# A change to a kernel

A Trainium2 kernel in raw Bass. Each change is traced through the code before it is run; then its result is given, and at the end why.

## The inputs

From the reference program:

~~~python
kernel_name = 'mk_macaron_d1_jaxref_r8_41ccc1'
~~~

The reference program's inputs, by name, type and shape:

~~~text
L0_attn_x: float32 [1, 2048, 128]
L0_attn_W_kv: float32 [128, 32]
L0_attn_g_kv: float32 [32]
L0_attn_W_kdec: float32 [32, 128]
L0_attn_W_vdec: float32 [32, 128]
L0_attn_W_q: float32 [128, 64]
L0_attn_W_qdec: float32 [64, 128]
L0_attn_W_krope: float32 [128, 512]
L0_attn_W_qrope: float32 [64, 512]
L0_attn_W_o: float32 [128, 128]
L0_ffn_Wqkv: float32 [6, 128, 3072]
L0_ffn_q_scale: float32 [6, 64]
L0_ffn_k_scale: float32 [6, 64]
L0_ffn_Wo: float32 [6, 1024, 128]
L0_ffn_ln_g: float32 [6, 128]
L0_ffn_ln_b: float32 [6, 128]
L0_ffn_W1: float32 [6, 128, 682]
L0_ffn_b1: float32 [6, 682]
L0_ffn_W2: float32 [6, 341, 128]
L0_ffn_b2: float32 [6, 128]
~~~

## The kernel

This version passes the check below. Parts that the changes do not touch are left out, as marked.

~~~python
from contextlib import ExitStack
import numpy as np
import concourse.bass as bass
from concourse import mybir
class NormBuffers:
    def __init__(self, M, V, src, xc, sq, ve, rs, dg):
        self.M, self.V, self.src, self.xc, self.sq, self.ve, self.rs, self.dg = M, V, src, xc, sq, ve, rs, dg
ALU = mybir.AluOpType
ACT = mybir.ActivationFunctionType
F32 = mybir.dt.float32
BF16 = mybir.dt.bfloat16
X = mybir.AxisListType.X
P = 128
T = 2048
TILES = T // P
DEPTH = 6
HEADS = 16
DH = 64
WIN = 32
HU = 4
UT = HEADS // HU
UNITS = TILES * UT
KEYS = P + WIN
INNER = 341
CH = [(0, 128), (128, 128), (256, 85)]
G = 4
GT = T // G
NEG = -1.0e30
LN_EPS = 1e-5
QR, KR, CD, RD = 64, 32, 8, 32
# ... lines 31 to 43 stand in the diff
    " wl_in wl_zero wl_slots lat_ready lat_sq lat_q lat_ms lat_mse lat_pow lat_diag lat_rs lat_spread lat_kv v_mm v_copied"
    " a_ready b_ready ra_ready rb_ready rope_ready"
    " q_roped sel_ready sc_ready row_max row_top row_neg row_exp ptl_ready ptl_even ptl_odd pv_part ol_copied ol_summed"
    " ol_rec ol_normed"
    " lo_tr lo_copied lo_mm lo_added"
)
def tables():
    f = np.float32
    half = np.arange(0, DH, 2, dtype=f)
    inv = (f(1.0) / (f(10000.0) ** (half / f(DH)))).astype(f)
# ... lines 54 to 56 left out
    base = ((half + f(0.4 * DH)) / f(1.4 * DH)).astype(f)
    base = np.concatenate([base, base])
    local = (np.arange(T) % P - P // 2) / (WIN // 2)
    grow = base[None, :].astype(np.float64) ** local[:, None]
    cos, sin = np.cos(fr), np.sin(fr)
    sgn = np.concatenate([-np.ones(DH // 2), np.ones(DH // 2)])
    wc = np.stack([cos * grow, cos / grow], 1)
    ws = np.stack([sin * sgn * grow, sin * sgn / grow], 1)
    wc = wc.reshape(TILES, P, 2, DH).transpose(1, 0, 2, 3)
    ws = ws.reshape(TILES, P, 2, DH).transpose(1, 0, 2, 3)
    carry = (base.astype(np.float64) ** (P / (WIN // 2)))
    carry = np.concatenate([carry, carry])[:, None]
    i, j = np.arange(P)[:, None], np.arange(P)[None, :]
    main = np.where((j <= i) & (j >= i - WIN), 0.0, NEG)
    js = np.arange(WIN)[None, :]
    side = np.where((i < WIN) & (js >= i), 0.0, NEG)
    wmask = np.stack([np.concatenate([main, np.full((P, WIN), NEG)], 1),
# ... lines 74 to 84 left out
    out = dict(ident=np.eye(P), wc=wc, ws=ws, carry=carry, wmask=wmask, causal=causal, ac=ac, as_=as_)
    return {k: np.ascontiguousarray(v, dtype=f) for k, v in out.items()}
def macaron_kernel(nc, i, c, out):
    with ExitStack() as ctx:
        def sb(name, shape, dt=F32):
            return ctx.enter_context(nc.sbuf_tensor(name, shape, dt))
        z = {n: ctx.enter_context(nc.semaphore(n)) for n in SEMAPHORES.split()}
        x_res = sb("x_res", [P, T])
        x_a = sb("x_a", [P, 1 + T + P])
        x_b = sb("x_b", [P, 1 + T])
        ident = sb("ident", [P, P])
        ident_h = sb("ident_h", [P, P], BF16)
        wmask = sb("wmask", [P, 2, KEYS], BF16)
# ... lines 98 to 101 left out
        neg_half = sb("neg_half", [P, 2 * HU])
# ... lines 103 to 105 left out
        load_input(nc, z, c, x_dram, x_res, x_a, x_b, ident, ident_h, wmask, causal, carry_f, mean_w, ones_w, neg_half, zeros)
        outer_norm(nc, z, "na", 0, x_res, x_a, ident, mean_w, ones_w, neg_half)
        window_stack(nc, z, i, c, 0, G, x_a, x_b, ident, ident_h, wmask, carry_f, mean_w, ones_w, neg_half, zeros)
        mix(nc, z, 0, x_res, x_a)
        n1 = G + DEPTH * G
        outer_norm(nc, z, "nb", n1, x_res, x_a, ident, mean_w, ones_w, neg_half)
        latent_attention(nc, z, i, c, x_res, x_a, x_b, ident, ident_h, causal, ones_w, neg_half, zeros)
        outer_norm(nc, z, "nc", n1 + G, x_res, x_a, ident, mean_w, ones_w, neg_half)
        window_stack(nc, z, i, c, 1, n1 + 2 * G, x_a, x_b, ident, ident_h, wmask, carry_f, mean_w, ones_w, neg_half, zeros)
        mix(nc, z, 1, x_res, x_a)
        store_output(nc, z, out_dram, x_res, ident)
def load_input(nc, z, c, x_dram, x_res, x_a, x_b, ident, ident_h, wmask, causal, carry_f, mean_w, ones_w, neg_half, zeros):
    with ExitStack() as st:
        x_tok = st.enter_context(nc.sbuf_tensor("x_tok", [P, TILES, P], F32))
        wmask_f = st.enter_context(nc.sbuf_tensor("wmask_f", [P, 2, KEYS], F32))
# ... lines 121 to 124 left out
        def _(sp):
            sp.dma_start(ident[:, :], c["ident"]).then_inc(z["const_in"], 16)
# ... lines 127 to 132 left out
        def _(pool):
            nc.gpsimd.memset(mean_w[:, :], 1.0 / P).then_inc(z["consts_ready"], 1)
            nc.gpsimd.memset(neg_half[:, :], -0.5).then_inc(z["x_a_ready"], 1)
            nc.gpsimd.memset(ones_w[:, :], 1.0).then_inc(z["consts_ready"], 1)
            nc.gpsimd.memset(zeros[:, :], 0.0).then_inc(z["consts_ready"], 1)
            nc.gpsimd.memset(x_a[:, :], 0.0).then_inc(z["consts_ready"], 1)
            nc.gpsimd.memset(x_b[:, 0:1], 0.0).then_inc(z["consts_ready"], 1)
# ... lines 140 to 150 left out
        def _(dve):
            dve.wait_ge(z["const_in"], 64)
            nc.vector.tensor_copy(ident_h[:, :], ident[:, :]).then_inc(z["consts_ready"], 1)
            nc.vector.tensor_copy(wmask[:, :, :], wmask_f[:, :, :]).then_inc(z["consts_ready"], 1)
            nc.vector.tensor_copy(causal[:, :], causal_f[:, :]).then_inc(z["consts_ready"], 1)
# ... lines 156 to 167 left out
        mm = pe.matmul(b.V[:, m:m + 1], b.sq(n)[:, m * P:(m + 1) * P], mean_w[:, 0:1], start=True, stop=True)
# ... lines 169 to 172 left out
def norm_centre(nc, z, dve, b, q, n):
# ... lines 174 to 177 left out
    nc.vector.tensor_tensor(b.xc(n), b.src(n), b.M, ALU.subtract).then_inc(z["ln_centred"], 1)
# ... lines 179 to 183 left out
def norm_eps(nc, z, dve, b, q, n):
# ... lines 185 to 187 left out
    nc.vector.tensor_scalar(b.ve, b.V[:, 0:GT // P], LN_EPS, None, ALU.add).then_inc(z["vare_ready"], 1)
# ... lines 189 to 193 left out
def norm_diagonal(nc, z, dve, b, ident, q, n):
# ... lines 195 to 197 left out
    nc.vector.tensor_tensor(b.dg[:, :, :], ident[:, :].unsqueeze(1).to_broadcast([P, GT // P, P]),
                            b.rs.unsqueeze(2).to_broadcast([P, GT // P, P]), ALU.mult).then_inc(z["ln_diag"], 1)
def outer_norm(nc, z, tag, q0, x_res, x_a, ident, mean_w, ones_w, neg_half):
    with ExitStack() as st:
# ... lines 202 to 204 left out
        ps = st.enter_context(nc.psum_tensor(f"{tag}_ps", [P, 2, GT], F32))
# ... lines 206 to 211 left out
        def _(pe):
            pe.wait_ge(z["consts_ready"], 8)
# ... lines 214 to 228 left out
        def _(dve):
            for n in range(G + 1):
                if n < G:
                    norm_centre(nc, z, dve, b, q0 + n, n)
                if n >= 1:
                    m = n - 1
                    norm_eps(nc, z, dve, b, q0 + m, m)
                    norm_diagonal(nc, z, dve, b, ident, q0 + m, m)
                    dve.wait_ge(z["rstd_ready"], q0 + m + 1)
                    nc.vector.tensor_tensor(x_a[:, 1 + m * GT:1 + (m + 1) * GT], b.xc(m), b.V, ALU.mult).then_inc(z["ln_scaled"], 1)
def window_stack(nc, z, i, c, k, q0, x_a, x_b, ident, ident_h, wmask, carry_f, mean_w, ones_w, neg_half, zeros):
    with ExitStack() as st:
        def sb(name, shape, dt=F32):
            return st.enter_context(nc.sbuf_tensor(f"{name}_{k}", shape, dt))
        w_qkv = sb("w_qkv", [P, 3, HEADS * DH])
        w_o = sb("w_o", [P, HEADS * DH // P, P])
# ... lines 245 to 247 left out
        qk_sc = sb("qk_sc", [P, 2, DH])
        qk_sw = sb("qk_sw", [P, 2, DH])
        wcos = sb("wcos", [P, TILES + 1, 2, DH])
        wsin = sb("wsin", [P, TILES + 1, 2, DH])
        tab_c = sb("tab_c", [P, 2, 2, DH])
        tab_s = sb("tab_s", [P, 2, 2, DH])
        xs = sb("xs", [P, 2, P])
        QK = 2 * HU * DH
        sq = sb("sq", [P, 2, QK])
        ss = sb("ss", [P, 2, 2 * HU])
        ssm = sb("ssm", [P, 2, 2 * HU])
        inv = sb("inv", [P, 2, 2 * HU])
        qn = sb("qn", [P, 2, QK])
        t1 = sb("t1", [P, 2, QK])
        t2 = sb("t2", [P, 2, QK])
        rot = sb("rot", [P, 4, QK])
# ... lines 264 to 278 stand in the diff
        fdg = sb("fdg", [P, GT // P, P])
        fsc = sb("fsc", [P, GT])
        hm = sb("hm", [P, 4, GT])
        ps = st.enter_context(nc.psum_tensor(f"ps_{k}", [P, 8, 512], F32))
        fb = NormBuffers(
            M=ps[:, 0, :], V=ps[:, 1, :], src=lambda n: f2["src"][:, n % 2, :],
            xc=lambda n: f2["xc"][:, n % 2, :], sq=lambda n: f2["sq"][:, n % 2, :],
            ve=fsmall[:, 0, :], rs=fsmall[:, 1, :], dg=fdg)
        L0 = k * DEPTH
        side = ps[:, 6, 256:256 + HU * WIN]
        heads_qk = lambda t: t.rearrange("p (q h d) -> p q h d", q=2, h=HU)
        scores = ps[:, 2:4, 0:2 * KEYS].rearrange("p b (r j) -> p b r j", r=2)
        by_bank = lambda t: t.rearrange("p (r b) j -> p b r j", b=2)
        def slots(eng, slot):
            for s in range(8):
                slot(s, 0, "first")
            with eng.Fori(1, TILES // 2) as pair:
                for s in range(8):
                    slot(s, pair, "steady")
            for s in range(8):
                slot(s, TILES // 2, "last")
        def clock(L, s, pair, part):
            def live(lag):
                return {"first": s >= lag, "steady": True, "last": s < lag}[part]
            def had(lag, back):
                return part != "first" or s - lag - back >= 0
            def done(lag, back=0):
                return (L + L0) * UNITS + pair * 8 + (s - lag - back + 1)
            return live, had, done
        def tile_no(L, s, pair):
            return (L + L0) * (TILES + 1) + pair * 2 + (s // UT + 1)
        def tiles_out(L, s, pair):
            return (L + L0) * TILES + pair * 2 + (s - LAG_Y - (UT - 1)) // UT + 1
        block = st.enter_context(nc.Block())
        @block.sync
        def _(sp):
            sp.dma_start(wcos[:, 0:TILES], c["wc"]).then_inc(z["const_in"], 16)
            sp.dma_start(wsin[:, 0:TILES], c["ws"]).then_inc(z["const_in"], 16)
            hf = DH // 2
            def attention_weights(L):
                sp.dma_start(w_qkv[:, :, :], i["L0_ffn_Wqkv"][bass.ds(L, 1)].rearrange("a p (t n) -> p (a t) n", t=3)).then_inc(z["wa_in"], 16)
                sp.dma_start(w_o[:, :, :], i["L0_ffn_Wo"][bass.ds(L, 1)].rearrange("a (c p) n -> p (a c) n", p=P)).then_inc(z["wa_in"], 16)
            def attention_scales(L):
                for q, name in enumerate(("L0_ffn_q_scale", "L0_ffn_k_scale")):
                    row = i[name][bass.ds(L, 1)]
                    sp.dma_start(qk_sc[:, q, :], row.to_broadcast([P, DH])).then_inc(z["wa_in"], 16)
                    sp.dma_start(qk_sw[:, q, 0:hf], row[:, hf:DH].to_broadcast([P, hf])).then_inc(z["wa_in"], 16)
                    sp.dma_start(qk_sw[:, q, hf:DH], row[:, 0:hf].to_broadcast([P, hf])).then_inc(z["wa_in"], 16)
            def feed_forward_weights(L):
                sp.dma_start(w_1[:, :], i["L0_ffn_W1"][bass.ds(L, 1)].rearrange("a p n -> p (a n)")).then_inc(z["wf_in"], 16)
                whole = 2 * P
                sp.dma_start(w_2[:, 0:2, :], i["L0_ffn_W2"][bass.ds(L, 1), 0:whole].rearrange("a (c p) n -> p (a c) n", p=P)).then_inc(z["wf_in"], 16)
                sp.dma_start(w_2[0:INNER - whole, 2, :], i["L0_ffn_W2"][bass.ds(L, 1), whole:INNER].rearrange("a p n -> p (a n)")).then_inc(z["wf_in"], 16)
                with nc.allow_non_contiguous_dma(reason="vectors onto partitions"):
                    for q, name in enumerate(("L0_ffn_ln_g", "L0_ffn_ln_b", "L0_ffn_b2")):
                        sp.dma_start(vec[:, q:q + 1], i[name][bass.ds(L, 1)].rearrange("a p -> p a")).then_inc(z["wf_in"], 16)
                    for q in range(2):
                        for m, (lo, w) in enumerate(CH):
                            b1 = i["L0_ffn_b1"][bass.ds(L, 1), q * INNER + lo:q * INNER + lo + w]
# ... lines 338 to 340 left out
            feed_forward_weights(0)
            with sp.Fori(1, DEPTH) as L:
                sp.wait_ge(z["y_ready"], (L + L0) * TILES)
                attention_weights(L)
                sp.wait_ge(z["tab_ready"], (L + L0) * (2 * TILES + 2))
                attention_scales(L)
                sp.wait_ge(z["x_a_ready"], (L + L0) * G + 1)
# ... lines 348 to 359 stand in the diff
                    flat = lambda t: t[:, bass.ds(tile, 1)].rearrange("p a q d -> p (a q) d")
                    nc.gpsimd.tensor_tensor(tab_c[:, par], flat(wcos), qk_sc[:, :, :], ALU.mult).then_inc(z["tab_ready"], 1)
                    nc.gpsimd.tensor_tensor(tab_s[:, par], flat(wsin), qk_sw[:, :, :], ALU.mult).then_inc(z["tab_ready"], 1)
                pool.wait_ge(z["wa_in"], (L + L0 + 1) * WA)
# ... lines 364 to 370 stand in the diff
                                pool.wait_ge(z["t2_ready"], 2 * done(0, 2))
                            scaled_tables(pair * 2 + (par + 1), (par + 1) % 2)
                        pool.wait_ge(z["clamped"], done(0))
# ... lines 374 to 390 stand in the diff
                        nc.gpsimd.tensor_tensor(k_car[:, m % UT], qkt[:, m % 2, 2:4, P - WIN:P], carry_f[:, 0:1].unsqueeze(2).to_broadcast([P, 2, WIN]), ALU.mult).then_inc(z["k_carried"], 1)
                slots(pool, slot)
                for n in range(G):
# ... lines 394 to 400 stand in the diff
                def slot(s, pair, part):
                    live, had, done = clock(L, s, pair, part)
                    if live(0):
                        u = s % UT
                        pe.wait_ge(z["xs_ready"], 2 * tile_no(L, s, pair))
                        if had(0, 2):
                            pe.wait_ge(z["squared"], done(0, 2))
                            pe.wait_ge(z["normed"], done(0, 2))
# ... lines 409 to 429 stand in the diff
                        for b in range(2):
                            m = wmask[:, 0 if first else 1].unsqueeze(1).to_broadcast([P, 2, KEYS])
                            pe.matmul(scores[:, b], ident_h[:, :], m, start=True, stop=False, skip_group_check=True)
                            h0 = 64 * b
                            for r in range(2):
                                q = qkt[h0:h0 + 64, n % 2, r, :]
                                pe.matmul(scores[:, b, r, 0:P], q, qkt[h0:h0 + 64, n % 2, 2 + r, :],
                                          start=False, stop=False, skip_group_check=True)
                                mm = pe.matmul(scores[0:WIN, b, r, P:KEYS], q[:, 0:WIN], k_car[h0:h0 + 64, n % UT, r, :],
                                               start=False, stop=True, skip_group_check=True)
# ... lines 440 to 457 stand in the diff
                        if not live(LAG_V):
                            mm.then_inc(z["vs_ready"], 1)
                    if live(LAG_V):
                        n = (s - LAG_V) % 8
                        if had(LAG_V, 1) and not live(LAG_P):
                            pe.wait_ge(z["v_read"], done(LAG_V, 1))
                        mm = pe.matmul(ps[:, 6, 0:256], xs[:, n // UT, :], w_qkv[:, 2, (n % UT) * 256:(n % UT + 1) * 256],
                                       start=True, stop=True)
                        mm.then_inc(z["v_ready"], 1)
# ... lines 467 to 476 stand in the diff
                                           start=(m == 0), stop=(m == 2 * UT - 1))
                        mm.then_inc(z["y_ready"], 1)
                    if live(LAG_O):
                        n = (s - LAG_O) % 8
                        pe.wait_ge(z["pt_read"], done(LAG_O))
                        pe.wait_ge(z["v_read"], done(LAG_O))
# ... lines 483 to 510 stand in the diff
                pe.wait_ge(z["x_b_ready"], (g + 1) * TILES)
                q1 = q0 + L * G
                def mean(n):
                    pe.wait_ge(z["sh_lo"], g * G + (n + 1))
                    pe.wait_ge(z["sh_hi"], g * G + (n + 1))
                    norm_mean(nc, z, pe, fb, mean_w, q1 + n, n)
                def up(n, m):
# ... lines 518 to 550 left out
        def _(act):
            with act.Fori(0, DEPTH) as L:
                def slot(s, pair, part):
                    live, had, done = clock(L, s, pair, part)
                    if live(0):
                        act.wait_ge(z["qk_ready"], done(0))
                        if had(0, 2):
                            act.wait_ge(z["summed"], done(0, 2))
                        nc.scalar.activation(sq[:, s % 2], ps[:, s % 2, :], ACT.Square).then_inc(z["squared"], 1)
                    if live(LAG_T):
                        n = (s - LAG_T) % 8
                        act.wait_ge(z["tr_ready"], done(LAG_T))
# ... lines 563 to 597 stand in the diff
                        act.wait_ge(z["v_read"], done(LAG_O))
                        nc.scalar.copy(v_car[P - WIN:P, n % UT], vt[P - WIN:P, n]).then_inc(z["v_carried"], 1)
                slots(act, slot)
                g = L + L0
                q1 = q0 + L * G
                def shift(n):
                    act.wait_ge(z["x_b_ready"], g * TILES + 4 * (n + 1))
                    if n >= 2:
                        act.wait_ge(z["ln_centred"], q1 + (n - 1))
                    nc.scalar.copy(f2["src"][0:64, n % 2, :], x_b[0:64, 1 + n * GT:1 + (n + 1) * GT]).then_inc(z["sh_lo"], 1)
                def gelu(n, m):
# ... lines 609 to 613 left out
                    nc.scalar.activation(f2["gl"][0:w, j % 2, :], ps[0:w, 4 + j % 2, :], ACT.Gelu,
                                         bias=vec[0:w, 6 + m:7 + m]).then_inc(z["gelu_ready"], 1)
# ... lines 616 to 622 left out
                        norm_square(nc, z, act, fb, q1 + n + 1, n + 1)
                    gelu(n, 1)
                    gelu(n, 2)
                    if n + 2 < G:
                        shift(n + 2)
        @block.vector
        def _(dve):
# ... lines 630 to 658 stand in the diff
                            dve.wait_ge(z["t1_ready"], done(0, 2))
                            dve.wait_ge(z["t2_ready"], 2 * done(0, 2))
                        ib = inv[:, s % 2].unsqueeze(2).to_broadcast([P, 2 * HU, DH])
                        nc.vector.tensor_tensor(qn[:, s % 2].rearrange("p (h d) -> p h d", d=DH),
                                                ps[:, s % 2].rearrange("p (h d) -> p h d", d=DH), ib, ALU.mult).then_inc(z["normed"], 1)
                    if live(0) and s % UT == 1:
                        if had(0, 2):
# ... lines 666 to 683 stand in the diff
                        cols = bass.ds(tile * P + 1, P)
                        nc.vector.tensor_tensor(x_b[:, cols], ps[:, 7, 384:512], x_a[:, cols], ALU.add).then_inc(z["x_b_ready"], 1)
                    if live(0):
                        par, hf = s // UT, DH // 2
                        dve.wait_ge(z["normed"], done(0))
                        dve.wait_ge(z["tab_ready"], 2 * tile_no(L, s, pair))
                        if had(0, 2):
                            dve.wait_ge(z["rotated"], done(0, 2))
                        a, b = heads_qk(t2[:, s % 2]), heads_qk(qn[:, s % 2])
                        for lo, hi in ((0, hf), (hf, 0)):
                            sn = tab_s[:, par, :, lo:lo + hf].unsqueeze(2).to_broadcast([P, 2, HU, hf])
                            nc.vector.tensor_tensor(a[:, :, :, lo:lo + hf], b[:, :, :, hi:hi + hf], sn, ALU.mult).then_inc(z["t2_ready"], 1)
                def shifted(tile, par):
                    nc.vector.tensor_copy(xs[0:64, par, :], x_a[0:64, bass.ds(tile * P + 1, P)]).then_inc(z["xs_ready"], 1)
                    nc.vector.tensor_copy(xs[64:P, par, :], x_a[64:P, bass.ds(tile * P, P)]).then_inc(z["xs_ready"], 1)
                dve.wait_ge(z["x_a_ready"], (L + L0) * G + 1)
# ... lines 700 to 702 left out
                g = L + L0
                q1 = q0 + L * G
                def affine(n):
# ... lines 706 to 708 left out
                    nc.vector.scalar_tensor_tensor(fsc[:, :], fb.xc(n), vec[:, 0:1], fb.V, ALU.mult, ALU.mult).then_inc(z["ln_scaled"], 1)
# ... lines 710 to 712 left out
                    nc.vector.tensor_scalar(f2["xn"][:, n % 2, :], fsc[:, :], vec[:, 1:2], None, ALU.add).then_inc(z["ln_ready"], 1)
                def prod(n, m):
# ... lines 715 to 719 left out
                    nc.vector.scalar_tensor_tensor(hm[0:w, j % 4, :], ps[0:w, 2 + j % 2, :], vec[0:w, 3 + m:4 + m],
                                                   f2["gl"][0:w, j % 2, :], ALU.add, ALU.mult).then_inc(z["prod_ready"], 1)
                def shift(n):
                    dve.wait_ge(z["x_b_ready"], g * TILES + 4 * (n + 1))
                    if n >= 2:
                        dve.wait_ge(z["ln_centred"], q1 + (n - 1))
                    nc.vector.tensor_copy(f2["src"][64:P, n % 2, :], x_b[64:P, n * GT:(n + 1) * GT]).then_inc(z["sh_hi"], 1)
# ... lines 727 to 731 left out
                norm_diagonal(nc, z, dve, fb, ident, q1, 0)
                affine(0)
                for n in range(G):
# ... lines 735 to 741 left out
                    if n + 1 < G:
                        norm_diagonal(nc, z, dve, fb, ident, q1 + n + 1, n + 1)
# ... lines 744 to 747 left out
                    cols = slice(1 + n * GT, 1 + (n + 1) * GT)
                    nc.vector.scalar_tensor_tensor(x_a[:, cols], ps[:, 6 + n % 2, :], vec[:, 2:3], x_b[:, cols],
                                                   ALU.add, ALU.add).then_inc(z["x_a_ready"], 1)
def copy_on_pool(nc, dst, src, zeros):
    return nc.gpsimd.tensor_tensor(dst, src, zeros, ALU.add)
def mix(nc, z, k, x_res, x_a):
    with nc.Block() as block:
        @block.vector
        def _(dve):
            nc.vector.scalar_tensor_tensor(x_res[:, :], x_a[:, 1:1 + T], 0.5, x_res[:, :], ALU.mult, ALU.add).then_inc(z["mixed"], 1)
def store_output(nc, z, out_dram, x_res, ident):
# ... lines 759 to 782 left out
def latent_attention(nc, z, i, c, x_res, x_a, x_b, ident, ident_h, causal, ones_w, neg_half, zeros):
    VW = CD + 1
    with ExitStack() as st:
        def sb(name, shape, dt=F32):
            return st.enter_context(nc.sbuf_tensor(name, shape, dt))
# ... lines 788 to 822 left out
        ps = st.enter_context(nc.psum_tensor("ps_l", [P, 8, 512], F32))
        scale = 1.0 / float(np.sqrt(np.float32(QD)))
# ... lines 825 to 865 left out
        def _(pool):
# ... lines 867 to 882 left out
            def pair_slots(pair, b):
# ... lines 884 to 887 left out
                for h in range(2):
                    nc.gpsimd.tensor_tensor(vp[:, b, h, :, 0:VW], vall[:, :, bass.ds(pair * 2 + h, 1), :].rearrange("p t a d -> p t (a d)"),
                                            zeros[:, 0:VW].unsqueeze(1).to_broadcast([P, TILES, VW]), ALU.add).then_inc(z["wl_slots"], 1)
            def keys(pair, b):
                for n in range(G):
                    pool.wait_ge(z["ra_ready"], pair * len(items) + (G + n + 1))
                    pool.wait_ge(z["rb_ready"], pair * len(items) + (G + n + 1))
                    nc.gpsimd.tensor_tensor(kT[:, b, n * GT:(n + 1) * GT], ra[:, n % 2, :], rb[:, n % 2, :], ALU.add).then_inc(z["rope_ready"], 1)
# ... lines 896 to 903 left out
        def _(pe):
            pe.wait_ge(z["wl_in"], WL)
            pe.wait_ge(z["wl_zero"], WZ - 2)
            for n in range(G):
                cols = slice(1 + n * GT, 1 + (n + 1) * GT)
# ... lines 909 to 912 left out
                pe.matmul(ps[0:QR, 1, :], wl_q[:, :], x_a[:, cols], start=True, stop=True).then_inc(z["lat_ready"], 1)
# ... lines 914 to 932 left out
            def rope(pair, j, half):
                w, n = items[j]
                first = isinstance(pair, int)
                cols = slice(1 + n * GT, 1 + (n + 1) * GT)
# ... lines 937 to 955 left out
            def scores(pair, b, y):
# ... lines 957 to 977 left out
            def strips_sum(pair, x):
                w = 32 * min(4, rows[x][1] + 1)
                pe.wait_ge(z["ol_copied"], pair * len(rows) + (x + 1))
                pe.matmul(ps[:, 6, P + x * VW:P + (x + 1) * VW], osb[0:w, x % 2, :], sel[0:w, :], start=True, stop=True,
                          skip_group_check=True).then_inc(z["ol_summed"], 1)
# ... lines 983 to 1025 left out
        def _(act):
            for n in range(G):
# ... lines 1028 to 1031 left out
                nc.scalar.copy(qc[:, n * GT:(n + 1) * GT], ps[0:QR, 1, :]).then_inc(z["lat_q"], 1)
            def exps(pair, y):
# ... lines 1034 to 1037 left out
                nc.scalar.activation(prow[:, y % RX, 0:width(y)], ps[:, y % 4, 0:width(y)],
                                     ACT.Exp, bias=rng[:, x % RX:x % RX + 1], scale=scale).then_inc(z["row_exp"], 1)
            def turned(pair, y):
# ... lines 1041 to 1043 left out
                nc.scalar.copy(ptl[:, y % 4, 0:width(y)], ps[:, 4 + y % 2, 0:width(y)]).then_inc(z["ptl_even"], 1)
# ... lines 1045 to 1057 left out
        def _(dve):
            for n in range(G):
                cols = slice(n * GT, (n + 1) * GT)
# ... lines 1061 to 1063 left out
                nc.vector.tensor_scalar(lms[:, :], ps[:, 2, 0:GT // P], RMS_EPS, None, ALU.add).then_inc(z["lat_mse"], 1)
# ... lines 1065 to 1067 left out
                nc.vector.tensor_tensor(ldg, ident[:, :].unsqueeze(1).to_broadcast([P, GT // P, P]),
                                        lrs[:, :].unsqueeze(2).to_broadcast([P, GT // P, P]), ALU.mult).then_inc(z["lat_diag"], 1)
# ... lines 1070 to 1073 left out
                nc.vector.scalar_tensor_tensor(kvc[:, cols], ps[0:KR, 0, :], g_kv[:, 0:1], lrb, ALU.mult, ALU.mult).then_inc(z["lat_kv"], 1)
# ... lines 1075 to 1078 left out
            nc.vector.tensor_reduce(sel[:, :], ident[:, :].rearrange("p (j c) -> p c j", j=4)[:, 0:VW, :], X, ALU.add).then_inc(z["sel_ready"], 1)
            nc.vector.memset(lrec[:, :, :], 0.0).then_inc(z["ol_normed"], 1)
            dve.wait_ge(z["wl_zero"], WZ)
            def rope(pair, b, j, half):
                w, n = items[j]
                cols = slice(n * GT, (n + 1) * GT)
                if half == "a":
# ... lines 1086 to 1092 left out
                    nc.vector.tensor_tensor(ra[:, j % 2, :], ps[:, 7, :], ac[:, cols], ALU.mult).then_inc(z["ra_ready"], 1)
                else:
                    dve.wait_ge(z["b_ready"], pair * len(items) + (j + 1))
                    nc.vector.tensor_tensor(rb[:, j % 2, :], ps[:, 7, :], as_[:, cols], ALU.mult).then_inc(z["rb_ready"], 1)
                    if w == "q":
                        dve.wait_ge(z["ra_ready"], pair * len(items) + (j + 1))
                        dve.wait_ge(z["rb_ready"], pair * len(items) + (j + 1))
                        for h in range(2):
                            hp = slice(64 * h, 64 * h + 64)
                            nc.vector.tensor_tensor(qm[hp, b, h, cols], ra[hp, j % 2, :], rb[hp, j % 2, :], ALU.add).then_inc(z["q_roped"], 1)
            def maxima(pair, y):
# ... lines 1104 to 1107 left out
                nc.vector.tensor_reduce(rpm[:, x % RX, m:m + 1], ps[:, y % 4, 0:width(y)], X, ALU.max).then_inc(z["row_max"], 1)
# ... lines 1109 to 1113 left out
                nc.vector.tensor_reduce(rmx[:, x % RX:x % RX + 1], rpm[:, x % RX, 0:m + 1], X, ALU.max).then_inc(z["row_top"], 1)
# ... lines 1115 to 1117 left out
                nc.vector.tensor_scalar(rng[:, x % RX:x % RX + 1], rmx[:, x % RX:x % RX + 1], -scale, None, ALU.mult).then_inc(z["row_neg"], 1)
# ... lines 1119 to 1129 left out
            def norm(pair):
# ... lines 1131 to 1133 left out
                nc.vector.reciprocal(lrec[:, :, :], both[:, :, :, CD:VW].rearrange("p h t a -> p h (t a)")).then_inc(z["ol_rec"], 1)
                dve.wait_ge(z["ol_rec"], pair + 1)
                nc.vector.tensor_tensor(oall[:, :, bass.ds(pair * 2 * CD, 2 * CD)].rearrange("p t (h d) -> p h t d", h=2), both[:, :, :, 0:CD],
                                        lrec[:, :, :].unsqueeze(3).to_broadcast([P, 2, TILES, CD]), ALU.mult).then_inc(z["ol_normed"], 1)
# ... lines 1138 to 1155 left out
            for n in range(G):
                cols = slice(n * GT, (n + 1) * GT)
# ... lines 1158 to 1160 left out
                nc.vector.tensor_tensor(x_res[:, cols], ps[:, 2 + n % 2, :], x_res[:, cols], ALU.add).then_inc(z["lo_added"], 1)
# ... lines 1162 to 1180 left out
~~~

## The check

Each version is built for the chip and then run in the instruction-level simulator with its race detector on. The run must end, and the outputs must be finite and agree with the reference within bounds. A version can fail by a data race, a semaphore race, a deadlock, NaN or inf, wrong values, a read of memory that it has not written, or a refusal by the build. The simulator fills memory that was never written with NaN and refuses most reads of bytes that still belong to an earlier tile.

## Change 1, to the kernel above

~~~diff
--- before.py
+++ after.py
@@ -31,13 +31,13 @@
 QD = CD + RD
 RMS_EPS = 1e-6
 PAIRS = HEADS // 2
-LAG_V, LAG_T, LAG_S, LAG_P, LAG_O, LAG_OT, LAG_Y = 1, 2, 3, 4, 5, 6, 7
+LAG_R, LAG_V, LAG_T, LAG_S, LAG_P, LAG_O, LAG_Y = 1, 1, 2, 3, 4, 5, 6
 WA, WF = 16 * 8, 16 * 12
 SEMAPHORES = (
     "const_in consts_ready x_in wa_in wf_in"
     " xs_ready tab_ready qk_ready squared summed clamped inv_ready normed t1_ready t2_ready rotated"
-    " tr_ready tr_read s_ready k_carried maxed centred exped pt_ready pt_copied pt_read v_ready vs_ready v_read"
-    " o_ready v_carried recip_ready o_normed ot_ready ot_read y_ready x_b_ready"
+    " tr_ready tr_read s_ready k_carried maxed negated exped recip_ready weighted pt_ready pt_copied pt_read v_ready vs_ready v_read"
+    " o_ready v_carried ot_read y_ready x_b_ready"
     " sh_lo sh_hi mean_ready ln_centred ln_squared var_ready vare_ready pow_ready ln_diag rstd_ready ln_scaled ln_ready"
     " up_ready gelu_ready prod_ready down_ready x_a_ready"
     " xt_ready x_res_ready mixed out_t_ready out_ready stored"
@@ -264,15 +264,14 @@
         qkt = sb("qkt", [P, 2, 4, P])
         k_car = sb("k_car", [P, UT, 2, WIN])
         mx = sb("mx", [P, 2, HU])
-        cen = sb("cen", [P, 2, HU, KEYS])
+        nmx = sb("nmx", [P, 2, HU])
+        sums = sb("sums", [P, 2, HU])
         prob = sb("prob", [P, 2, HU, KEYS])
         pt = sb("pt", [P, 2, HU, P])
         pts = sb("pts", [P, 2, HU, WIN])
-        AW = DH + 1
-        vt = sb("vt", [P, 8, HU, AW])
-        v_car = sb("v_car", [P, UT, HU, AW])
+        vt = sb("vt", [P, 8, HU, DH])
+        v_car = sb("v_car", [P, UT, HU, DH])
         rec = sb("rec", [P, 2, HU])
-        on = sb("on", [P, 2, HU * DH])
         ots = sb("ots", [P, 8, 2, P])
         f2 = {n: sb("f" + n, [P, 2, GT]) for n in ("src", "xc", "sq", "xn", "gl")}
         fsmall = sb("fsmall", [P, 2, GT // P])
@@ -348,12 +347,11 @@
                 feed_forward_weights(L)
         @block.gpsimd
         def _(pool):
-            nc.gpsimd.memset(vt[:, :, :, :], 1.0).then_inc(z["consts_ready"], 1)
             nc.gpsimd.memset(k_car[:, :, :, :], 0.0).then_inc(z["consts_ready"], 1)
             nc.gpsimd.memset(v_car[:, :, :, :], 0.0).then_inc(z["consts_ready"], 1)
             nc.gpsimd.memset(wcos[:, TILES], 0.0).then_inc(z["consts_ready"], 1)
             nc.gpsimd.memset(wsin[:, TILES], 0.0).then_inc(z["consts_ready"], 1)
-            pool.wait_ge(z["consts_ready"], 8 + 5 * (k + 1))
+            pool.wait_ge(z["consts_ready"], 8 + 4 * (k + 1))
             pool.wait_ge(z["const_in"], 64 + 32 * (k + 1))
             with pool.Fori(0, DEPTH) as L:
                 def scaled_tables(tile, par):
@@ -364,7 +362,7 @@
                 scaled_tables(0, 0)
                 def slot(s, pair, part):
                     live, had, done = clock(L, s, pair, part)
-                    r2, r4, par = s % 2, s % 4, s // UT
+                    r2, par = s % 2, s // UT
                     if live(0):
                         if s % UT == 1:
                             if had(0, 2):
@@ -374,17 +372,20 @@
                         if had(0, 2):
                             pool.wait_ge(z["normed"], done(0, 2))
                         nc.gpsimd.tensor_tensor(inv[:, r2], ssm[:, r2], neg_half[:, 0:2 * HU], ALU.pow).then_inc(z["inv_ready"], 1)
+                    if live(LAG_R):
+                        n = (s - LAG_R) % 8
+                        pool.wait_ge(z["t1_ready"], done(LAG_R))
+                        pool.wait_ge(z["t2_ready"], 2 * done(LAG_R))
+                        if had(LAG_R, 4):
+                            pool.wait_ge(z["tr_ready"], done(LAG_R, 4))
+                        nc.gpsimd.tensor_tensor(rot[:, n % 4], t1[:, n % 2], t2[:, n % 2], ALU.add).then_inc(z["rotated"], 1)
+                    if live(0):
                         pool.wait_ge(z["normed"], done(0))
                         pool.wait_ge(z["tab_ready"], 2 * tile_no(L, s, pair))
                         if had(0, 2):
                             pool.wait_ge(z["rotated"], done(0, 2))
                         cb = tab_c[:, par].unsqueeze(2).to_broadcast([P, 2, HU, DH])
                         nc.gpsimd.tensor_tensor(heads_qk(t1[:, r2]), heads_qk(qn[:, r2]), cb, ALU.mult).then_inc(z["t1_ready"], 1)
-                        pool.wait_ge(z["t1_ready"], done(0))
-                        pool.wait_ge(z["t2_ready"], 2 * done(0))
-                        if had(0, 4):
-                            pool.wait_ge(z["tr_ready"], done(0, 4))
-                        nc.gpsimd.tensor_tensor(rot[:, r4], t1[:, r2], t2[:, r2], ALU.add).then_inc(z["rotated"], 1)
                     if live(LAG_S):
                         m = (s - LAG_S) % 8
                         pool.wait_ge(z["s_ready"], done(LAG_S))
@@ -394,7 +395,7 @@
                     norm_rstd(nc, z, pool, fb, neg_half, q0 + L * G + n, n)
         @block.tensor
         def _(pe):
-            pe.wait_ge(z["consts_ready"], 8 + 5 * (k + 1))
+            pe.wait_ge(z["consts_ready"], 8 + 4 * (k + 1))
             with pe.Fori(0, DEPTH) as L:
                 pe.wait_ge(z["wa_in"], (L + L0 + 1) * WA)
                 pe.wait_ge(z["x_a_ready"], (L + L0) * G + 1)
@@ -409,21 +410,18 @@
                         pe.matmul(ps[:, s % 2, :], xs[:, s // UT, :], w_qkv[:, 0:2, u * 256:(u + 1) * 256],
                                   start=True, stop=True).then_inc(z["qk_ready"], 1)
                     if live(LAG_T):
-                        bank = 4 + (3 * s) % 2
                         pe.wait_ge(z["rotated"], done(LAG_T))
-                        if had(LAG_P, 1):
-                            pe.wait_ge(z["pt_read"], done(LAG_P, 1))
-                        elif had(LAG_T, 2):
-                            pe.wait_ge(z["tr_read"], done(LAG_T, 2))
+                        if had(LAG_T, 1):
+                            pe.wait_ge(z["tr_read"], done(LAG_T, 1))
                         for m in range(4):
-                            mm = pe.transpose(ps[:, bank, m * P:(m + 1) * P],
+                            mm = pe.transpose(ps[:, 4, m * P:(m + 1) * P],
                                               rot[:, (s - LAG_T) % 4, m * P:(m + 1) * P], ident[:, :])
                         mm.then_inc(z["tr_ready"], 1)
                     if live(LAG_S):
                         n = (s - LAG_S) % 8
                         pe.wait_ge(z["tr_read"], done(LAG_S))
                         if had(LAG_S, 1):
-                            pe.wait_ge(z["centred"], done(LAG_S, 1))
+                            pe.wait_ge(z["exped"], done(LAG_S, 1))
                         if had(LAG_S, UT):
                             pe.wait_ge(z["k_carried"], done(LAG_S, UT))
                         first = part == "first" and n < UT
@@ -440,18 +438,13 @@
                         mm.then_inc(z["s_ready"], 1)
                     if live(LAG_P):
                         n = (s - LAG_P) % 8
-                        bank = 4 + (3 * s + 1) % 2
-                        pe.wait_ge(z["exped"], done(LAG_P))
-                        if had(LAG_OT, 1):
-                            pe.wait_ge(z["ot_read"], done(LAG_OT, 1))
-                        else:
-                            pe.wait_ge(z["tr_read"], done(LAG_T, 1))
+                        pe.wait_ge(z["weighted"], done(LAG_P))
                         if part != "last" or s <= LAG_V:
                             pe.wait_ge(z["v_read"], done(LAG_V, 1))
                         if had(LAG_P, 1):
                             pe.wait_ge(z["pt_read"], done(LAG_P, 1))
                         for h in range(HU):
-                            mm = pe.transpose(ps[:, bank, h * P:(h + 1) * P], prob[:, n % 2, h, 0:P], ident[:, :])
+                            mm = pe.transpose(ps[:, 5, h * P:(h + 1) * P], prob[:, n % 2, h, 0:P], ident[:, :])
                         mm.then_inc(z["pt_ready"], 1)
                         for h in range(HU):
                             mm = pe.transpose(side[0:WIN, h * WIN:(h + 1) * WIN], prob[0:WIN, n % 2, h, P:KEYS], ident[0:WIN, 0:WIN])
@@ -467,10 +460,6 @@
                     yt = live(LAG_Y) and (s - LAG_Y) % UT == UT - 1
                     if yt:
                         pe.wait_ge(z["ot_read"], done(LAG_Y))
-                        if part != "last" or s <= LAG_O:
-                            pe.wait_ge(z["o_normed"], done(LAG_O, 1))
-                        else:
-                            pe.wait_ge(z["o_normed"], (L + L0 + 1) * UNITS)
                         base = (s - LAG_Y - (UT - 1)) % 8
                         for m in range(2 * UT):
                             mm = pe.matmul(ps[:, 7, 384:512], w_o[:, m, :], ots[:, base + m // 2, m % 2, :],
@@ -483,28 +472,17 @@
                         if had(LAG_O, UT - 1):
                             pe.wait_ge(z["v_carried"], done(LAG_O, UT - 1))
                         if had(LAG_O, 1):
-                            pe.wait_ge(z["o_normed"], done(LAG_O, 1))
+                            pe.wait_ge(z["ot_read"], done(LAG_O, 1))
                         if had(LAG_Y, 1) and (s - LAG_Y - 1) % UT == UT - 1:
                             pe.wait_ge(z["x_b_ready"], tiles_out(L, s - 1, pair))
+                        def head(h):
+                            return ps[64 * (h % 2):64 * (h % 2) + 64, 7, h // 2 * P:(h // 2 + 1) * P]
                         for h in range(HU):
-                            o = ps[:, 7, h * AW:(h + 1) * AW]
-                            pe.matmul(o, pt[:, n % 2, h, :], vt[:, n, h, :], start=True, stop=False, skip_group_check=True)
-                            mm = pe.matmul(o[0:WIN], pts[P - WIN:P, n % 2, h, :], v_car[P - WIN:P, n % UT, h, :],
-                                           start=False, stop=True, skip_group_check=True, tile_position=(P - WIN, 0))
+                            pe.matmul(head(h), vt[:, n, h, :], pt[:, n % 2, h, :], start=True, stop=False, skip_group_check=True)
+                        for h in range(HU):
+                            mm = pe.matmul(head(h)[:, 0:WIN], v_car[P - WIN:P, n % UT, h, :], pts[P - WIN:P, n % 2, h, :],
+                                           start=False, stop=True, skip_group_check=True, tile_position=(P - WIN, 64 * (h % 2)))
                         mm.then_inc(z["o_ready"], 1)
-                    if live(LAG_OT):
-                        n = (s - LAG_OT) % 8
-                        bank = 4 + (3 * s + 2) % 2
-                        pe.wait_ge(z["o_normed"], done(LAG_OT))
-                        if live(LAG_T):
-                            pe.wait_ge(z["tr_read"], done(LAG_T))
-                        elif s <= LAG_P:
-                            pe.wait_ge(z["pt_read"], done(LAG_P, 1))
-                        else:
-                            pe.wait_ge(z["ot_read"], done(LAG_OT, 2))
-                        for m in range(2):
-                            mm = pe.transpose(ps[:, bank, m * P:(m + 1) * P], on[:, n % 2, m * P:(m + 1) * P], ident[:, :])
-                        mm.then_inc(z["ot_ready"], 1)
                 slots(pe, slot)
                 g = L + L0
                 pe.wait_ge(z["wf_in"], (g + 1) * WF)
@@ -563,35 +541,38 @@
                         if had(LAG_T, 2):
                             act.wait_ge(z["s_ready"], done(LAG_T, 2))
                             act.wait_ge(z["k_carried"], done(LAG_T, 2))
-                        nc.scalar.copy(qkt[:, n % 2].rearrange("p a t -> p (a t)"), ps[:, 4 + (3 * s) % 2, :]).then_inc(z["tr_read"], 1)
+                        nc.scalar.copy(qkt[:, n % 2].rearrange("p a t -> p (a t)"), ps[:, 4, :]).then_inc(z["tr_read"], 1)
                     if live(LAG_P):
                         n = (s - LAG_P) % 8
                         act.wait_ge(z["pt_ready"], done(LAG_P))
                         if had(LAG_P, 2):
                             act.wait_ge(z["o_ready"], done(LAG_P, 2))
-                        nc.scalar.copy(pt[:, n % 2].rearrange("p a t -> p (a t)"), ps[:, 4 + (3 * s + 1) % 2, :]).then_inc(z["pt_copied"], 1)
+                        nc.scalar.copy(pt[:, n % 2].rearrange("p a t -> p (a t)"), ps[:, 5, :]).then_inc(z["pt_copied"], 1)
                         if live(LAG_V):
                             act.wait_ge(z["v_ready"], done(LAG_V))
                         else:
                             act.wait_ge(z["vs_ready"], (L + L0) * (LAG_P - LAG_V) + (s - LAG_V + 1))
                         nc.scalar.copy(pts[P - WIN:P, n % 2].rearrange("p a t -> p (a t)"), side[0:WIN]).then_inc(z["pt_read"], 1)
+                    if live(LAG_S):
+                        n = (s - LAG_S) % 8
+                        act.wait_ge(z["negated"], done(LAG_S))
+                        if had(LAG_S, 2):
+                            act.wait_ge(z["pt_ready"], done(LAG_S, 2))
+                            act.wait_ge(z["pt_read"], done(LAG_S, 2))
+                        for h in range(HU):
+                            e = nc.scalar.activation(prob[:, n % 2, h, :], scores[:, h % 2, h // 2, :], ACT.Exp, scale=float(DH) ** 0.5,
+                                                     bias=nmx[:, n % 2, h:h + 1], accum_out=sums[:, n % 2, h:h + 1])
+                        e.then_inc(z["exped"], 1)
                     if live(LAG_V):
                         n = (s - LAG_V) % 8
                         act.wait_ge(z["v_ready"], done(LAG_V))
                         if had(LAG_V, 7):
                             act.wait_ge(z["v_carried"], done(LAG_V, 7))
                         nc.scalar.copy(vt[:, n, :, 0:DH], ps[:, 6, 0:256].rearrange("p (h d) -> p h d", h=HU)).then_inc(z["v_read"], 1)
-                    if live(LAG_OT):
-                        n = (s - LAG_OT) % 8
-                        act.wait_ge(z["ot_ready"], done(LAG_OT))
-                        nc.scalar.copy(ots[:, n].rearrange("p a t -> p (a t)"), ps[:, 4 + (3 * s + 2) % 2, 0:256]).then_inc(z["ot_read"], 1)
-                    if live(LAG_S):
-                        n = (s - LAG_S) % 8
-                        act.wait_ge(z["centred"], done(LAG_S))
-                        if had(LAG_S, 2):
-                            act.wait_ge(z["pt_ready"], done(LAG_S, 2))
-                            act.wait_ge(z["pt_read"], done(LAG_S, 2))
-                        nc.scalar.activation(prob[:, n % 2], cen[:, n % 2], ACT.Exp, scale=float(DH) ** 0.5).then_inc(z["exped"], 1)
+                    if live(LAG_O):
+                        n = (s - LAG_O) % 8
+                        act.wait_ge(z["o_ready"], done(LAG_O))
+                        nc.scalar.copy(ots[:, n].rearrange("p a t -> p (a t)"), ps[:, 7, 0:2 * P]).then_inc(z["ot_read"], 1)
                     if live(LAG_O):
                         n = (s - LAG_O) % 8
                         act.wait_ge(z["o_ready"], done(LAG_O))
@@ -630,29 +611,35 @@
             with dve.Fori(0, DEPTH) as L:
                 def slot(s, pair, part):
                     live, had, done = clock(L, s, pair, part)
+                    if live(LAG_P):
+                        n = (s - LAG_P) % 8
+                        dve.wait_ge(z["exped"], done(LAG_P))
+                        if had(LAG_P, 2):
+                            dve.wait_ge(z["weighted"], done(LAG_P, 2))
+                        nc.vector.reciprocal(rec[:, n % 2], sums[:, n % 2]).then_inc(z["recip_ready"], 1)
+                        dve.wait_ge(z["recip_ready"], done(LAG_P))
+                        nc.vector.tensor_tensor(prob[:, n % 2], prob[:, n % 2], rec[:, n % 2].unsqueeze(2).to_broadcast([P, HU, KEYS]),
+                                                ALU.mult).then_inc(z["weighted"], 1)
                     if live(0):
                         dve.wait_ge(z["squared"], done(0))
                         if had(0, 2):
                             dve.wait_ge(z["clamped"], done(0, 2))
                         nc.vector.tensor_reduce(ss[:, s % 2], sq[:, s % 2].rearrange("p (h d) -> p h d", d=DH), X, ALU.add).then_inc(z["summed"], 1)
-                    if live(LAG_S):
-                        n = (s - LAG_S) % 8
-                        dve.wait_ge(z["s_ready"], done(LAG_S))
-                        if had(LAG_S, 2):
-                            dve.wait_ge(z["centred"], done(LAG_S, 2))
-                        m = mx[:, n % 2].rearrange("p (r b) -> p b r", b=2)
-                        nc.vector.tensor_reduce(m, scores, X, ALU.max).then_inc(z["maxed"], 1)
-                    if live(0):
                         dve.wait_ge(z["summed"], done(0))
                         if had(0, 2):
                             dve.wait_ge(z["inv_ready"], done(0, 2))
                         nc.vector.tensor_scalar(ssm[:, s % 2], ss[:, s % 2], 1e-24, None, ALU.max).then_inc(z["clamped"], 1)
                     if live(LAG_S):
+                        n = (s - LAG_S) % 8
+                        dve.wait_ge(z["s_ready"], done(LAG_S))
+                        if had(LAG_S, 2):
+                            dve.wait_ge(z["negated"], done(LAG_S, 2))
+                        m = mx[:, n % 2].rearrange("p (r b) -> p b r", b=2)
+                        nc.vector.tensor_reduce(m, scores, X, ALU.max).then_inc(z["maxed"], 1)
                         dve.wait_ge(z["maxed"], done(LAG_S))
                         if had(LAG_S, 2):
                             dve.wait_ge(z["exped"], done(LAG_S, 2))
-                        nc.vector.tensor_tensor(by_bank(cen[:, n % 2]), scores, m.unsqueeze(3).to_broadcast([P, 2, 2, KEYS]),
-                                                ALU.subtract).then_inc(z["centred"], 1)
+                        nc.vector.tensor_scalar(nmx[:, n % 2], mx[:, n % 2], -float(DH) ** 0.5, None, ALU.mult).then_inc(z["negated"], 1)
                     if live(0):
                         dve.wait_ge(z["inv_ready"], done(0))
                         if had(0, 2):
@@ -666,18 +653,6 @@
                             dve.wait_ge(z["v_ready"], done(0, 2))
                         shifted(pair * 2 + (s // UT + 1), (s // UT + 1) % 2)
                     yt = live(LAG_Y) and (s - LAG_Y) % UT == UT - 1
-                    if live(LAG_O):
-                        n = (s - LAG_O) % 8
-                        dve.wait_ge(z["o_ready"], done(LAG_O))
-                        if had(LAG_O, 2):
-                            dve.wait_ge(z["o_normed"], done(LAG_O, 2))
-                        o = ps[:, 7, 0:HU * AW].rearrange("p (h d) -> p h d", d=AW)
-                        nc.vector.reciprocal(rec[:, n % 2], o[:, :, DH]).then_inc(z["recip_ready"], 1)
-                        dve.wait_ge(z["recip_ready"], done(LAG_O))
-                        if had(LAG_O, 2):
-                            dve.wait_ge(z["ot_ready"], done(LAG_O, 2))
-                        nc.vector.tensor_tensor(on[:, n % 2].rearrange("p (h d) -> p h d", d=DH), o[:, :, 0:DH],
-                                                rec[:, n % 2].unsqueeze(2).to_broadcast([P, HU, DH]), ALU.mult).then_inc(z["o_normed"], 1)
                     if yt:
                         dve.wait_ge(z["y_ready"], tiles_out(L, s, pair))
                         tile = pair * 2 + (s - LAG_Y - (UT - 1)) // UT
~~~

### Trace

1. The diff in order.
- Lags: LAG_R=1 is new, LAG_O stays 5, LAG_Y becomes 6, LAG_OT is gone. Semaphores `centred`, `o_normed`, `ot_ready` go; `negated`, `weighted` come.
- Buffers: `cen`, `on` go; `nmx`, `sums` come; `vt`, `v_car` lose the ones column.
- Pool: four memsets, threshold `8 + 4 * (k + 1)`; the rot add moves one slot later.
- PE: transposes of q/k fixed in bank 4, of prob in bank 5; scores wait `exped`; y loses the `o_normed` wait; O writes transposed heads into bank 7, columns 0:256; the OT block goes.
- ACT: copies from banks 4 and 5, four Exp with bias and `accum_out`, `ots` copied from bank 7.
- DVE: recip and weighting of `prob` added, max then negate, the whole O block removed.

2. Does the constant count close? The memsets left are k_car, v_car, wcos and wsin, so k=0 gives 12 and k=1 gives 16, equal to both thresholds. `vt` is written by ACT before PE reads it (`v_read`), and its 64 columns are all written.

3. Pool. At slot s, rot takes unit s-1 after `t1_ready` done(1) and `t2_ready` 2*done(1). For s=5 it writes rot[0], last holding unit 0, and waits for `tr_ready` of unit 0, incremented at PE slot 2. t1 at slot s then waits for `rotated` of unit s-2, which was issued at slot s-1. In the last part LAG_R is live only at s=0, giving n=7, unit 63. Table reuse at s%4==1 needs t1 of unit s-2 complete; Pool waited for that count at slot s-1. Closed.

4. Bank 4: the transpose of unit s-2 waits for `tr_read` of s-3. Bank 5: unit s-4 waits for `pt_read` of s-5; `pt_copied` comes before `pt_read` on ACT, and the Trainium skill's PSUM page calls that queue strict FIFO. Bank 6: the side transposes wait for `v_read` of s-2 and ACT reads side after `v_ready` of s-1. In the last part s=1,2,3 use `vs_ready` counts 1,2,3, with three increments per layer. No gap.

5. Softmax. `mx` is stored as h=2r+b and Exp reads `scores[:, h % 2, h // 2, :]` with `nmx[h]`: the layouts match. exp(8s-8max) equals the old exp(8(s-max)). `sums` covers main and side keys, as the ones column did. Reuse of `prob` and `sums`: ACT waits for `pt_ready` and `pt_read` of s-5, and the former follows `weighted` and so the reciprocal. `nmx` reuse waits for `exped` of s-5. Scores banks 2,3: DVE's max finishes before `negated` lets ACT read, and PE waits for `exped`. Closed.

6. Is there a cycle? At slot s PE needs `weighted` of s-4. That needs `exped` of s-4, done by ACT at slot s-1 after `negated`, which DVE issues at slot s-1. DVE's weighting heads slot s and needs only that. ACT's `ots` copy needs O of slot s, and PE waits for it at s+1. No cycle.

7. O operands: vt [128 keys, 64] against pt [128 keys, 128 queries] gives [64, 128], placed at partitions 0 or 64. The side part takes row tile 96 and column tile 64*(h%2), agreeing with its start partitions. `ots` gets heads 2m and 2m+1 on the 128 partitions of chunk m, which suits `w_o`.

8. Written bits in bank 7. The first loop issues start=True for h=0,1,2,3; the second adds the side part with start=False. h=0 and h=2 both write quadrants 0 and 1 of bank 7, in columns 0:128 and 128:256. By the Trainium skill's PSUM page, a first matmul clears the bits of the whole 2 KiB bank over the quadrants it writes. So h=2 clears h=0's bits, h=3 clears h=1's, and the side matmuls of heads 0 and 1 overwrite columns 0:32. In tile 0, `v_car` is zero, so 32 queries of those heads become 0. The old loop finished each head before the next start. This is finite and wrong, visible only at the final comparison.

9. Bank 7 between y and O. Y is issued where (s-6)%4==3, first at pair 1, s=1 (slot 9, units 0..3). Is PE kept off the bank afterwards, while DVE reads y? At slot 9, PE writes columns 384:512 and increments `y_ready`, then issues O of unit 4 into columns 0:256. O's waits are `pt_read` and `v_read` of unit 4, `v_carried`, `ot_read` of unit 3, and `x_b_ready` only if `(s - LAG_Y - 1) % UT == UT - 1`. At s=1 that is (-6)%4=2, so no `x_b_ready` wait. It comes one slot later.

10. Does DVE order itself instead? Before, its O block ran before `if yt` in the same slot and waited for `o_ready` done(LAG_O), so y was read after that slot's O. That block is removed. At slot 9 DVE waits for `exped` of unit 5, `s_ready` of unit 6, `inv_ready`, `v_ready` of unit 7 and then `y_ready`; none follows O of unit 4. So `nc.vector.tensor_tensor(x_b[:, cols], ps[:, 7, 384:512], ...)` is unordered with PE's writes to bank 7 in all quadrants, and with ACT's `ots` copy of unit 4 from the same bank. The columns are disjoint, but the PSUM page makes any two engines on one bank and quadrant collide, reads against reads included. The suspicion stands.

11. Opposite direction: y waits for `ot_read` of unit s-6, the latest O issued, so y itself does not meet ACT's read. After the layer, `x_b_ready` (g+1)*TILES covers the bank readers before the feed-forward part.

12. Two faults stand. The unordered bank 7 accesses arise during layer 0 at slot 9 and again for each tile, with no semaphore path on any schedule; the lost sums of step 8 are also certain, but show at the final comparison. The forecast is that the race on bank 7 is reported first, with wrong values behind it if bank sharing were let through.

Verdict before the run: it fails with a data race (chance of passing: 4 in 100).

### Result

The version failed with a data race.

~~~text
PsumBankConflict: PSUM bank conflict (core 0): DVE READ(ps_0) and the earlier PE WRITE(ps_0) both use PSUM bank 7, partitions 0-31, and nothing orders them: the earlier instruction is PE instruction #252 and engine DVE is only synchronized with PE instructions through #249.
Prior Instruction I-1133 :  PE Matmult out=[dt.float32@ps_0_set+3712:[[4096, 64], [1, 128]]] in=[dt.float32@pt_0_set+256:[[1024, 128], [1, 128]], dt.float32@vt_0_set+1152:[[2048, 128], [1, 64]]] start_tensor_calc=True stop_tensor_calc=False tile_size=(128, 64) tile_position=(0, 0) 
Current Instruction I-2749 : DVE TensorTensor out=[dt.float32@x_b_set:R[DVE_tmp_2760][[2049, 128], [1, 128]]] in=[dt.float32@ps_0_set+3968:[[4096, 128], [1, 128]], dt.float32@x_a_set:R[DVE_tmp_2758][[2177, 128], [1, 128]]] op=AluOpType.add  update:S[x_b_ready]++1
~~~

## Trying a fix

Steps 9 and 10 found this: PE #252 is the O matmul at `ps_0`+3712, columns 128:256 of bank 7, and the DVE add reads y at +3968, columns 384:512. O must wait for `x_b_ready` in y's own slot; step 8's overwritten partial sums are mended too.

~~~diff
--- before.py
+++ after.py
@@ -474,11 +474,10 @@
                         if had(LAG_O, 1):
                             pe.wait_ge(z["ot_read"], done(LAG_O, 1))
-                        if had(LAG_Y, 1) and (s - LAG_Y - 1) % UT == UT - 1:
-                            pe.wait_ge(z["x_b_ready"], tiles_out(L, s - 1, pair))
+                        if yt:
+                            pe.wait_ge(z["x_b_ready"], tiles_out(L, s, pair))
                         def head(h):
                             return ps[64 * (h % 2):64 * (h % 2) + 64, 7, h // 2 * P:(h // 2 + 1) * P]
                         for h in range(HU):
                             pe.matmul(head(h), vt[:, n, h, :], pt[:, n % 2, h, :], start=True, stop=False, skip_group_check=True)
-                        for h in range(HU):
                             mm = pe.matmul(head(h)[:, 0:WIN], v_car[P - WIN:P, n % UT, h, :], pts[P - WIN:P, n % 2, h, :],
                                            start=False, stop=True, skip_group_check=True, tile_position=(P - WIN, 64 * (h % 2)))
~~~

At pair 1, s=1, `tiles_out` gives 1 in layer 0, which DVE's add supplies; its waits need nothing from that slot's O, so no cycle appears. At the last s=5 no O is live, and the feed-forward wait covers the bank. Each head now adds its side part before a later start clears its bits. A remaining risk is a fault in the new softmax order or `accum_out` that the race hid. Chance of passing: 83 in 100.

The patched version passed the check.

The run confirms that the patched version passes; it was not run on a chip. The patch cures the fault: O in y's slot, and so ACT's `ots` copy, now waits for DVE's read. It gives up the overlap of that O with the add, and keeps the change's softmax, lags and transposed heads. The merged head loop rode along and no run tested it alone. PE's wait was not the only order open: DVE could instead wait for `ot_read` of that slot's O before its add, with the old `x_b_ready` wait kept; no run tried that.

## Why change 1 failed

The deciding rule is the Trainium skill's PSUM page: two engines that access one bank and quadrant at the same time collide, disjoint columns included. A chip could be harmed too, wherever the two accesses overlap in time: that page measured PE writes against VectorE reads.

Before the change, DVE's `o_ready` wait put the y read after the same slot's O, and the `x_b_ready` wait held back the next slot's. With the first gone, the second came one slot too late.

The trace in hindsight. The forecast was right. Steps 9 and 10 decided it, naming the very pair. Step 12 is false in "arise during layer 0 at slot 9 and again for each tile". The last y is at s=5 of the last part, where `live(LAG_O)` needs s < 5, so no O follows it: 15 of 16 tiles in each layer are exposed. Step 8's "In tile 0, `v_car` is zero" holds only in layer 0 of each stack, since the memset stands before the layer loop; in later layers the mask makes tile 0's side weights 0, so those queries become 0 all the same. The result settles the race. Step 8's cleared bits were not run separately; code and the PSUM page support it. The patched version lacks that fault: its single loop finishes each head before the next one starts. No deciding step rested on left-out lines.

To carry over. When a change removes a consumer block, list the waits that go with it, and check whether a later access by that engine relied on them for its order against another engine's access to the same memory. In PSUM, the same memory means the same bank and quadrant, whatever the columns, and reads against reads count.
